# A change to a kernel

A Trainium2 kernel in raw Bass. Each change is traced through the code before it is run; then its result is given, and at the end why.

## The inputs

From the reference program:

~~~python
kernel_name = 'mk_vit_tower_cls_d2_tok_img1024_r4_761f64'
~~~

The reference program's inputs, by name, type and shape:

~~~text
x: float32 [16, 3, 96, 96]
cls_tok: float32 [1, 1, 256]
L0_tok_Wp: float32 [768, 256]
L0_tok_bp: float32 [256]
L0_tok_ln1_g: float32 [768]
L0_tok_ln1_b: float32 [768]
L0_tok_ln2_g: float32 [256]
L0_tok_ln2_b: float32 [256]
L0_attn_Wq: float32 [256, 256]
L0_attn_bq: float32 [256]
L0_attn_Wk: float32 [256, 256]
L0_attn_bk: float32 [256]
L0_attn_Wv: float32 [256, 256]
L0_attn_bv: float32 [256]
L0_attn_Wo: float32 [256, 256]
L0_attn_bo: float32 [256]
L0_ffn_centroids: float32 [8, 256]
L0_ffn_ln_g: float32 [8, 256]
L0_ffn_ln_b: float32 [8, 256]
L0_ffn_w1: float32 [8, 1024, 256]
L0_ffn_b1: float32 [8, 1024]
L0_ffn_w2: float32 [8, 256, 1024]
L0_ffn_b2: float32 [8, 256]
L1_attn_w_q: float32 [256, 256]
L1_attn_w_k: float32 [256, 256]
L1_attn_w_v: float32 [256, 256]
L1_attn_w_o: float32 [256, 256]
L1_ffn_router_w: float32 [256, 8]
L1_ffn_router_b: float32 [8]
L1_ffn_w1: float32 [8, 256, 2048]
L1_ffn_w2: float32 [8, 1024, 256]
~~~

## The kernel

This version passes the check below. Parts that the changes do not touch are left out, as marked.

~~~python
from contextlib import ExitStack
import numpy as np
import concourse.bass as bass
from concourse import mybir
P = 128
IMAGES, CHANNELS, SIDE, PATCH = 16, 3, 96, 16
GRID = SIDE // PATCH
SEQ = GRID * GRID + 1
TOKENS = IMAGES * SEQ
TILES = -(-TOKENS // P)
ROWS = TILES * P
D = 256
DC = D // P
PD = PATCH * PATCH * CHANNELS
PC = PD // P
HEADS, HD = 16, 16
PAIRS = IMAGES // 2
PW = 2 * SEQ
# ... lines 19 to 33 left out
SCALE = HD ** -0.5
# ... lines 35 to 43 left out
def constant_columns():
    p = np.arange(P)[:, None]
    token = np.arange(ROWS).reshape(TILES, P).T
# ... lines 47 to 57 left out
    tables = {
        "ident": np.eye(P),
# ... lines 60 to 66 left out
        "of_image": (image[:, :, None] == np.arange(IMAGES)).reshape(P, -1),
# ... lines 68 to 70 left out
        "first": (valid[:, :, None] * (EXPERTS - np.arange(EXPERTS))).reshape(P, -1),
        "full": np.broadcast_to(WIN * np.arange(1, 1 + SPILLS), (P, SPILLS)),
        "own_window": np.broadcast_to(WIN * own_block - 1, (P, EXPERTS)),
        "to_spill": np.broadcast_to(WIN * (STATIC - own_block), (P, EXPERTS)),
        "last_slot": WIN * LAST_BLOCK + p,
        "upto": np.broadcast_to(np.tril(np.ones((EXPERTS, EXPERTS))).reshape(-1), (P, EXPERTS * EXPERTS)),
        "slot": np.broadcast_to(1 + np.arange(WIN), (P, WIN)),
        "window": np.broadcast_to(np.arange(SPILLS + 2), (P, SPILLS + 2)),
    }
    row_tables = {
        "image_of": (flat // SEQ)[None, :] == np.arange(IMAGES)[:, None],
        "patch_row": np.pad(np.stack([(flat % SEQ == 0), (flat % SEQ != 0)]), ((0, IMAGES - 2), (0, 0))),
    }
    where, at = {}, 0
    for name, table in tables.items():
        where[name] = (at, at + table.shape[1])
        at += table.shape[1]
    join = lambda ts: np.concatenate([np.asarray(t, np.float32) for t in ts.values()], 1)
# ... lines 89 to 95 stand in the diff
            return ctx.enter_context(nc.sbuf_tensor(name, shape, dt))
        def sem(name):
            return ctx.enter_context(nc.semaphore(name))
        slots_in = nc.dram_tensor("slots_in", [SLOTS, D], F32)
        slots_out = nc.dram_tensor("slots_out", [SLOTS, D], F32)
        slot_row = nc.dram_tensor("slot_row", [P, TILES], F32)
        cst = sb("cst", [P, CONST.shape[1]])
        def table(name, rows=P):
            a, b = CONST_AT[name]
            return cst[0:rows, a:b]
        cst_rows = sb("cst_rows", CONST_ROWS.shape)
        image_of, patch_row = cst_rows[:, 0:ROWS], cst_rows[0:2, ROWS:2 * ROWS]
        ident = table("ident")
        identb = sb("identb", [P, P], BF16)
        causal_b = sb("causal_b", [P, 8 * SEQ], BF16)
        earlier_b = sb("earlier_b", [P, P], BF16)
        ones_b = sb("ones_b", [P, P], BF16)
        arena = sb("arena", [P, RING0 * SLOT0])
        late = arena[:, EARLY0 * SLOT0:]
        patches = late[:, 0:TILES * PD].rearrange("p (t d) -> p t d", d=PD)
        wide = late[:, TILES * PD:TILES * PD + IMAGES * D]
        rest = late[:, TILES * PD + IMAGES * D:]
        patchT = wide[:, 0:PC * ROWS].rearrange("p (t c n) -> p t c n", c=PC, n=P)
        vD = wide[0:PW].rearrange("p (i d) -> p i d", d=D)
        wp_s = sb("wp_s", [P, PC, D])
        ln1_s = sb("ln1_s", [P, 2, PC])
        sums_s = sb("sums_s", [2, D])
# ... lines 123 to 126 left out
        bp_s = sb("bp_s", [P, D])
# ... lines 128 to 173 left out
        qr, kr = (patches[:].rearrange("p t d -> p (t d)")[:, i * DC * ROWS:(i + 1) * DC * ROWS].rearrange("p (c n) -> p c n", n=ROWS)
# ... lines 175 to 205 left out
        wpg_s = rest[:, 0:PC * D].rearrange("p (c n) -> p c n", n=D)
# ... lines 207 to 218 left out
        psum = ctx.enter_context(nc.psum_tensor("psum", [P, 8, 512], F32))
        block = None
        S = {}
        def s(name):
            if name not in S:
                S[name] = sem(name)
            return S[name]
        class Chain:
            def __init__(self, eng, name):
                self.eng, self.sem, self.n, self.base = eng, s(name), 0, 0
            def __call__(self, ins):
                ins.then_inc(self.sem, 1)
                self.n += 1
                self.eng.wait_ge(self.sem, self.base + self.n)
            def post(self, ins):
                ins.then_inc(self.sem, 1)
                self.n += 1
                return self.n
            def until(self, ticket):
                self.eng.wait_ge(self.sem, ticket)
            def loop(self, index, per):
                self.start, self.per = self.n, per
                self.base = index * per
            def again(self, offset):
                self.n = self.start + offset
            def end(self, count):
                self.base, self.n = 0, self.start + count
# ... lines 246 to 258 stand in the diff
            sp.dma_start(cst[:, CONST_FIRST:], const[:, CONST_FIRST:]).then_inc(s("in_const"), 16)
            sp.dma_start(cst_rows[:, 0:ROWS], const_rows[:, 0:ROWS]).then_inc(s("in_const"), 16)
            sp.dma_start(wo0_s[:], wo0[:]).then_inc(s("in_attn0"), 16)
            sp.dma_start(bo0_s[:], bo0.rearrange("(a d) -> a d", a=1).to_broadcast([P, D])).then_inc(s("in_attn0"), 16)
            sp.dma_start(cent_s[:], cent[:]).then_inc(s("in_moe0"), 16)
            sp.dma_start(par_s[:, 0:EXPERTS, :], par_0.rearrange("e p n -> p e n")).then_inc(s("in_moe0"), 16)
            sp.dma_start(b2_last, b2_0[EXPERTS - 1:EXPERTS, :].to_broadcast([P, D])).then_inc(s("in_moe0"), 16)
            sp.dma_start(wa1_s[:], wa1[:]).then_inc(s("in_attn1"), 16)
            sp.dma_start(router_s[:], router[:]).then_inc(s("in_moe1"), 16)
            sp.dma_start(routerb_s[:], router_b.rearrange("(a d) -> a d", a=1).to_broadcast([P, EXPERTS])).then_inc(s("in_moe1"), 16)
        def loads_gpsimd(pool):
            pool.dma_start(cst_rows[0:2, ROWS:], const_rows[0:2, ROWS:]).then_inc(s("in_rows"), 16)
            pool.dma_start(cls_s[:], cls_ln2b[:]).then_inc(s("in_rows"), 16)
            for dst, src in ((bp_s, bp), (ln2g_s, ln2_g)):
                pool.dma_start(dst[:], src.rearrange("(a d) -> a d", a=1).to_broadcast([P, D])).then_inc(s("in_rows"), 16)
        def zeros_sync(sp):
            sp.wait_ge(s("zeros"), 1)
            for slots in (slots_in, slots_out):
                sp.dma_start(slots[:, :].rearrange("(w p) d -> p w d", p=P),
                             zero[:].rearrange("p (o d) -> p o d", o=1).to_broadcast([P, SLOTS // P, D])).then_inc(s("slots_zeroed"), 16)
# ... lines 279 to 304 left out
        def rows_scalar(act, layer):
            kind, dst = (1, xd) if layer == 0 else (0, x)
            act.wait_ge(s("shift_ready"), 1 + 2 * layer)
            for i in range(ON_SCALAR):
                nc.scalar.activation(dst[:, i, :], h[:, i, :], ACT.Identity, bias=shift_both[:, kind, i:i + 1],
                                     scale=rstd_both[:, kind, i:i + 1]).then_inc(s("rows_normed"), 1)
        EMBED_STAGES = [("patch", 0), ("weights", 0), ("y", 0), ("h", 0), ("y", 1), ("shift", 0), ("y", 2), ("h", 1), ("y", 3), ("shift", 1),
                        ("h", 2), ("y", 4), ("shift", 2), ("h", 3), ("h", 4), ("x", 3), ("x", 4)]
        EMBED_POWERS = [("patch", 0), ("patch", 1), ("y", 0), ("patch", 2), ("h", 0), ("patch", 3), ("y", 1), ("y", 2), ("patch", 4), ("h", 1),
                        ("y", 3), ("h", 2), ("y", 4), ("h", 3), ("h", 4)]
        POWERS_OF = {"patch": 0, "y": 1, "h": 2}
# ... lines 316 to 318 left out
        def embed_vector(dve, do):
# ... lines 320 to 325 left out
                return sc[:, i % 2, 0, 0:D]
            def mean_of(kind, i):
                return mv3[:, POWERS_OF[kind], i, 0:1]
            def rstd_of(kind, i):
                return rstd3[:, POWERS_OF[kind], i:i + 1]
            def statistics(kind, i, src, groups=1):
                width = src.shape[-1] // groups
                for g in range(groups):
                    counted = do.post(nc.vector.bn_stats(stats[:, i, g, :], src[:, g * width:(g + 1) * width]))
                do.until(counted)
                do(nc.vector.bn_aggr(mv3[:, POWERS_OF[kind], i, :], stats[:, i, 0:groups, :]))
                nc.vector.tensor_scalar(veps3[:, POWERS_OF[kind], i:i + 1], mv3[:, POWERS_OF[kind], i, 1:2], EPS, None,
                                        ALU.add).then_inc(s("veps_ready"), 1)
            def power_done(kind, i):
                dve.wait_ge(s("rstd_ready"), EMBED_POWERS.index((kind, i)) + 1)
            for stage, i in EMBED_STAGES:
                if stage == "patch":
                    dve.wait_ge(s(f"in_patch{i}"), 16)
# ... lines 344 to 363 stand in the diff
                elif stage == "h":
                    power_done("y", i)
                    do(nc.vector.tensor_tensor(rstd_of("y", i), rstd_of("y", i), table("is_patch")[:, i:i + 1], ALU.mult))
                    do(nc.vector.scalar_tensor_tensor(out=centred(i), in0=x[:, i, :], scalar=mean_of("y", i), in1=ln2g_s[:],
                                                      op0=ALU.subtract, op1=ALU.mult))
                    dve.wait_ge(s("cls_ps"), i + 1 + i % 2)
                    nc.vector.scalar_tensor_tensor(out=h[:, i, :], in0=centred(i), scalar=rstd_of("y", i), in1=row_bank(i),
                                                   op0=ALU.mult, op1=ALU.add).then_inc(s("h_made"), 1)
                    dve.wait_ge(s("h_made"), i + 1)
                    statistics("h", i, h[:, i, :])
                elif stage == "shift":
                    power_done("h", i)
                    nc.vector.scalar_tensor_tensor(out=shift3[:, i:i + 1], in0=rstd_of("h", i), scalar=-1.0, in1=mean_of("h", i),
                                                   op0=ALU.mult, op1=ALU.mult).then_inc(s("shift3_ready"), 1)
                else:
                    power_done("h", i)
                    nc.vector.tensor_scalar(x[:, i, :], h[:, i, :], mean_of("h", i), rstd_of("h", i),
                                            ALU.subtract, ALU.mult).then_inc(s("x_normed"), 1)
# ... lines 382 to 395 left out
        def embed_gpsimd(pool):
            pool.wait_ge(s("in_first"), 16)
            measured, varied = 0, 0
            for kind, i in EMBED_POWERS:
                k = POWERS_OF[kind]
                if kind == "patch" and i > 0:
                    varied += 1
                    pool.wait_ge(s("patch_var"), varied)
                    nc.gpsimd.tensor_scalar(veps3[:, k, i:i + 1], patch_var[:, i:i + 1], EPS, None, ALU.add).then_inc(s("pool_own"), 1)
                    pool.wait_ge(s("pool_own"), varied)
                else:
                    measured += 1
                    pool.wait_ge(s("veps_ready"), measured)
                nc.gpsimd.tensor_tensor(rstd3[:, k, i:i + 1], veps3[:, k, i:i + 1], table("minus_half")[:, 0:1],
                                        ALU.pow).then_inc(s("rstd_ready"), 1)
        def two_banks(c):
            b = 2 * (c % 2)
            return psum[:, b:b + 2, :].rearrange("p b n -> p (b n)")[:, 0:ROWS]
        def row_bank(i):
# ... lines 415 to 434 stand in the diff
                                     scale=rstd3[:, POWERS_OF["h"], i:i + 1]).then_inc(s("x_scaled"), 1)
        def constants_scalar(act):
            act.wait_ge(s("in_const"), 32)
            nc.scalar.activation(earlier_b[:], table("earlier"), ACT.Copy)
# ... lines 439 to 445 stand in the diff
            else:
                pe.wait_ge(s("x_normed"), i + 1 - EMBED_ON_SCALAR)
            for c in range(DC):
                last = nc.tensor.transpose(bank(turned_bank(i))[:, c * P:(c + 1) * P], x[:, i, c * P:(c + 1) * P], ident)
            last.then_inc(s("turned_ps"), 1)
        def turn_embedded_scalar(act, i):
            act.wait_ge(s("turned_ps"), i + 1)
            nc.scalar.activation(xT[:, :, i * P:(i + 1) * P], bank(turned_bank(i))[:, 0:DC * P].rearrange("p (c n) -> p c n", n=P),
# ... lines 454 to 469 stand in the diff
                    pe.wait_ge(s("in_rows"), 64)
# ... lines 471 to 493 stand in the diff
            for i in range(EMBED_ON_SCALAR):
                turn_embedded_tensor(pe, i)
        def turn_tensor(pe, i, layer):
            pe.wait_ge(s("h_added"), layer * TILES + i + 1)
            for c in range(DC):
                last = nc.tensor.transpose(psum[:, i, c * P:(c + 1) * P], h[:, i, c * P:(c + 1) * P], ident)
            last.then_inc(s("turned_ps"), 1)
        def turn_scalar(act, dst, turned):
            for i in range(TILES):
                act.wait_ge(s("turned_ps"), turned * TILES + i + 1)
                nc.scalar.activation(dst[:, :, i * P:(i + 1) * P], psum[:, i, 0:DC * P].rearrange("p (c n) -> p c n", n=P),
                                     ACT.Copy).then_inc(s("turned"), 1)
        swapped = patches[:].rearrange("p t d -> p (t d)")[:, 2 * DC * ROWS:2 * DC * ROWS + 4 * HALF].rearrange("p (s n) -> p s n", n=HALF)
        def bank(b, parts=P):
            return psum[0:parts, b, :]
        def keep_warm(pe, b, count):
            for _ in range(count):
                nc.tensor.matmul(bank(b)[:, 0:8 * SEQ], identb[:], causal_b[:], start=True, stop=True)
        def attention(layer):
# ... lines 513 to 521 left out
                return [("qk", g, c, half) for c in range(DC) for g in (Q, K)]
            by_key = [("t", p) for p in range(PAIRS)]
            if layer == 0:
                units = values[0:2] + queries_keys(0) + by_key[0:4] + values[2:4] + by_key[4:8] + queries_keys(1)
            else:
                units = values + queries_keys(0) + by_key + queries_keys(1)
            banks = 6 if layer == 0 else 8
            def read_count(upto, kind):
                return sum(unit[0] == kind for unit in units[:upto + 1])
            def unit_psum(n, parts=P):
                return psum[0:parts, unit_bank(n), :]
            def unit_bank(n):
                return 4 + n - LATE if layer == 0 and n >= LATE else n % banks
            LATE = len(units) - len(queries_keys(1))
            def project_tensor(pe, first=0, end=len(units)):
                for n in range(first, end):
                    unit = units[n]
                    if n >= banks and (layer == 1 or n < LATE + 2):
# ... lines 540 to 548 stand in the diff
                        turn_embedded_tensor(pe, 4)
                    if layer == 0 and n == 10:
                        pe.wait_ge(s("turned"), TILES)
                    if unit[0] == "t":
                        p = unit[1]
                        pe.wait_ge(s("v_read" + L), DC * (p // (PAIRS // 2) + 1))
                        for j in range(2):
                            for c in range(DC):
                                last = nc.tensor.transpose(
                                    unit_psum(n, PW)[:, j * D + c * P:j * D + (c + 1) * P],
                                    vT[:, c, 2 * p + j, :, :].rearrange("p o k -> p (o k)"), ident)
                    else:
                        _, g, c, half = unit
                        for k in range(DC):
                            last = nc.tensor.matmul(unit_psum(n)[:, 0:HALF], weights[:, k, g, c * P:(c + 1) * P],
                                                    src[:, k, half * HALF:(half + 1) * HALF], start=(k == 0), stop=(k == DC - 1))
                    last.then_inc(s("unit" + L), 1)
            def values_twice(c, half):
                return vT[:, c, half * IMAGES // 2:(half + 1) * IMAGES // 2, :, :]
            def twice(tokens):
                return tokens.rearrange("p (i o k) -> p i o k", o=1, k=SEQ).to_broadcast([P, IMAGES // 2, 2, SEQ])
# ... lines 570 to 580 left out
            def rotate_vector(dve, half):
                images = lambda a: a.rearrange("p (i k) -> p i k", k=SEQ)
                over_images = lambda name: table(name).rearrange("p (o k) -> p o k", o=1).to_broadcast([P, IMAGES // 2, SEQ])
# ... lines 584 to 608 left out
            def project_scalar(act):
                for n, unit in enumerate(units):
# ... lines 611 to 623 left out
                    if unit[0] == "t":
# ... lines 625 to 630 left out
                        nc.scalar.activation(vD[:, 2 * p:2 * p + 2, :], unit_psum(n, PW).rearrange("p (j d) -> p j d", d=D),
                                             ACT.Copy).then_inc(s("t_read" + L), 1)
            def scores_psum(buf):
                return psum[:, 2 * buf:2 * buf + 2, 0:8 * SEQ]
            def scores_tensor(pe, p, buf):
# ... lines 636 to 639 left out
                for c in range(DC):
                    columns = slice(c * 4 * SEQ, (c + 1) * 4 * SEQ)
                    for j in range(2):
                        rows = slice(64 * j, 64 * j + QPAD)
                        for r in range(2):
                            if layer == 0:
                                block = slice(64 * r, 64 * r + QPAD)
                                nc.tensor.matmul(bank(2 * buf + r)[rows, columns], identb[block, block], causal_b[block, columns],
                                                 start=True, stop=False)
                            last = nc.tensor.matmul(bank(2 * buf + r)[rows, columns], qW[64 * r:64 * r + 64, buf, c, j, :],
# ... lines 650 to 654 left out
            def turn_probs_tensor(pe, p, buf):
# ... lines 656 to 658 left out
                for g in range(8):
                    last = nc.tensor.transpose(bank(4 + g // 4, PW)[:, (g % 4) * P:(g % 4 + 1) * P],
                                               prob[:, buf, 2 * g:2 * g + 2, :].rearrange("p a k -> p (a k)"), ident)
                last.then_inc(s("pT_ps"), 1)
            def output_tensor(pe, p, buf):
                pe.wait_ge(s("pT_ready"), done + p + 1)
                pe.wait_ge(s("vM_ready"), done + p + 1)
                dst = bank(6 + buf)
                for g in range(8):
                    r, c, hp = g // 4, (g // 2) % 2, g % 2
                    row = 64 * r + 32 * hp
                    for j in range(2):
                        nc.tensor.matmul(dst[row:row + 32, c * PW + j * SEQ:c * PW + (j + 1) * SEQ],
                                         vM[:, buf, j, c * P + row:c * P + row + 32],
                                         pT[:, buf, g, 64 * j:64 * j + SEQ], start=True, stop=True, tile_position=(0, row))
                    last = nc.tensor.matmul(dst[row:row + 32, (DC + c) * PW:(DC + c + 1) * PW], table("head2", PW)[:, 0:2 * HD],
                                            pT[:, buf, g, :].rearrange("p (j q) -> p j q", j=2)[:, :, 0:SEQ],
                                            start=True, stop=True, tile_position=(0, row))
                last.then_inc(s("o_ps"), 1)
            def tensor(pe):
# ... lines 679 to 705 left out
                def finish(i):
# ... lines 707 to 709 left out
                    for c in range(DC):
                        if layer == 0:
                            last = nc.tensor.matmul(tile_bank(i), oT[:, c, i * P:(i + 1) * P], wo0_s[:, c, :], start=(c == 0), stop=(c == DC - 1))
                        else:
                            last = nc.tensor.transpose(tile_bank(i)[:, c * P:(c + 1) * P], oT[:, c, i * P:(i + 1) * P], ident)
# ... lines 715 to 726 left out
            def softmax_vector(dve, p, buf):
# ... lines 728 to 733 left out
                nc.vector.tensor_tensor(heads(sc[:, buf]), heads(scores_psum(buf)),
                                        smax[:, buf].rearrange("p r (n o) -> p r n o", o=1).to_broadcast([P, 2, 8, SEQ]),
                                        ALU.subtract).then_inc(s("sc_read"), 1)
            def output_vector(dve, p, buf):
                dve.wait_ge(s("o_ps"), done + p + 1)
                nc.vector.reciprocal(srec[:], bank(6 + buf)[:, DC * PW:2 * DC * PW]).then_inc(s("srec"), 1)
                dve.wait_ge(s("srec"), done + p + 1)
                dst = oT[:, :, bass.ds(p * PW, PW)]
                raw = bank(6 + buf)[:, 0:DC * PW].rearrange("p (c n) -> p c n", n=PW)
                rec = srec[:].rearrange("p (c n) -> p c n", n=PW)
                if layer == 0:
                    nc.vector.tensor_tensor(dst, raw, rec, ALU.mult).then_inc(s("o_read"), 1)
# ... lines 746 to 772 left out
            def spread_gpsimd(pool, p, buf):
# ... lines 774 to 777 left out
                for c in range(DC):
                    last = nc.gpsimd.tensor_tensor(
                        kM[:, buf, c, :, :, :],
                        kr[:, c, bass.ds(p * PW, PW)].rearrange("p (j o k) -> p j o k", o=1, k=SEQ).to_broadcast([P, 2, 4, SEQ]),
                        table("head4").rearrange("p (o a u) -> p o a u", o=1, u=1).to_broadcast([P, 2, 4, SEQ]), ALU.mult)
# ... lines 783 to 795 left out
            def mask_values_scalar(act, p, buf):
                act.wait_ge(s("o_read"), read + p - 1)
                of_heads = lambda a, odd: a.rearrange("p j (n a d) -> p (j n) a d", a=2, d=HD)[:, :, odd, :]
                for odd in range(2):
                    last = nc.scalar.activation(of_heads(vM[:, buf], odd), of_heads(vD[:, bass.ds(p * 2, 2), :], odd), ACT.Copy,
                                                scale=table("head2", PW)[:, odd * HD:odd * HD + 1])
                last.then_inc(s("vM_ready"), 1)
            def scalar(act):
                def step(p, buf):
# ... lines 805 to 807 left out
                    nc.scalar.activation(prob[:, buf].rearrange("p n k -> p (n k)"), sc[:, buf].rearrange("p r n -> p (r n)"), ACT.Exp,
                                         scale=SCALE if layer == 0 else qk_scale[:, 0:1]).then_inc(s("exp"), 1)
# ... lines 810 to 816 left out
                    nc.scalar.activation(pT[:, buf], psum[0:PW, 4:6, :].rearrange("p b (g n) -> p (b g) n", n=P),
                                         ACT.Copy).then_inc(s("pT_ready"), 1)
# ... lines 819 to 830 left out
        def moe(layer):
            L = f"_m{layer}"
            F1 = FF * (1 + layer)
            w1, w2 = (w1_0, w2_0) if layer == 0 else (w1_1, w2_1)
# ... lines 835 to 858 left out
            def logits_tensor(pe):
                def logits(i):
                    pe.wait_ge(s("turned"), (1 + layer) * TILES + i + 1)
                    for c in range(DC):
                        last = nc.tensor.matmul(bank(7)[:, i * EXPERTS:(i + 1) * EXPERTS], xT[:, c, i * P:(i + 1) * P],
# ... lines 864 to 873 left out
                ranks = bank(5)[:, 0:(TILES + 1) * EXPERTS]
                nc.tensor.matmul(ranks, earlier_b[:], hot[:].rearrange("p t e -> p (t e)"), start=True, stop=False)
                for u in range(TILES):
                    last = nc.tensor.matmul(ranks[:, (u + 1) * EXPERTS:].rearrange("p (t e) -> p t e", e=EXPERTS), ones_b[:],
                                            hot[:, u:u + 1, :].to_broadcast([P, TILES - u, EXPERTS]), start=False, stop=(u == TILES - 1))
                last.then_inc(s("ranks"), 1)
                keep_warm(pe, 4, 4)
            def route_vector(dve, do):
                T8 = [P, TILES, EXPERTS]
                per_expert = lambda a: a.rearrange("p (o e) -> p o e", o=1).to_broadcast(T8)
                per_row = lambda a: a.rearrange("p (t o) -> p t o", o=1).to_broadcast(T8)
# ... lines 885 to 887 left out
                logits = bank(7)[:, 0:TILES * EXPERTS].rearrange("p (t e) -> p t e", e=EXPERTS)
# ... lines 889 to 911 left out
                ranks = bank(5)[:, 0:TILES * EXPERTS].rearrange("p (t e) -> p t e", e=EXPERTS)
# ... lines 913 to 917 left out
                counts = bank(5)[:, TILES * EXPERTS:(TILES + 1) * EXPERTS]
                c5 = cmp[:, 0:EXPERTS * SPILLS].rearrange("p (e t) -> p e t", t=SPILLS)
                placed = do.post(nc.vector.tensor_tensor(mark, rank[:], per_expert(table("own_window")), ALU.add))
                do(nc.vector.tensor_tensor(c5, counts.rearrange("p (e o) -> p e o", o=1).to_broadcast([P, EXPERTS, SPILLS]),
                                           table("full").rearrange("p (o t) -> p o t", o=1).to_broadcast([P, EXPERTS, SPILLS]), ALU.is_gt))
                do(nc.vector.reduce_sum(nwin[:], c5, AX.X))
                c8 = cmp[:, EXPERTS * SPILLS:EXPERTS * (SPILLS + EXPERTS)].rearrange("p (e f) -> p e f", f=EXPERTS)
                do(nc.vector.tensor_tensor(c8, table("upto").rearrange("p (e f) -> p e f", f=EXPERTS),
                                           nwin[:].rearrange("p (o f) -> p o f", o=1).to_broadcast([P, EXPERTS, EXPERTS]), ALU.mult))
# ... lines 927 to 937 left out
            def tables_vector(dve, do):
                cw = cmp[:, 0:(SPILLS + 2) * EXPERTS].rearrange("p (w e) -> p w e", e=EXPERTS)
                do(nc.vector.tensor_tensor(cw, wend[:].rearrange("p (o e) -> p o e", o=1).to_broadcast([P, SPILLS + 2, EXPERTS]),
                                           table("window").rearrange("p (w o) -> p w o", o=1).to_broadcast([P, SPILLS + 2, EXPERTS]), ALU.is_le))
# ... lines 942 to 962 left out
            def route_scalar(act):
                rows_scalar(act, layer)
                if layer == 0:
                    act.wait_ge(s("shift_ready"), 2)
                    for i in range(TILES):
                        nc.scalar.activation(x[:, i, :], h[:, i, :], ACT.Identity, bias=shift_both[:, 0, i:i + 1],
                                             scale=rstd_both[:, 0, i:i + 1]).then_inc(s("skip_normed"), 1)
                act.wait_ge(s("gate_in"), 1 + layer)
                if layer == 0:
                    nc.scalar.activation(gate[:], gate[:], ACT.Exp, scale=-1.0).then_inc(s("gate_exp"), 1)
# ... lines 973 to 1007 left out
            def load_b2(sp, e, b):
                if layer == 0:
                    sp.dma_start(b2_s[:, b, :], b2_0[bass.ds(e, 1), :].to_broadcast([P, D])).then_inc(s(f"b2_in{b}"), 16)
            def weights_sync(sp):
# ... lines 1012 to 1019 left out
                sp.dma_start(slot_of_token, slot_row.rearrange("p t -> (p t)").rearrange("(a n) -> a n", a=1).to_broadcast([P, ROWS])).then_inc(s("row_in"), 16)
# ... lines 1021 to 1032 left out
                def load(w, u, b, slot, spilt):
# ... lines 1034 to 1036 left out
                    if layer == 0:
                        sp.wait_ge(s("hid_ready" + L), (w - 1) * FC)
                        sp.dma_start(par_s[:, EXPERTS if b == 1 else STATIC, :], par_0[bass.ds(e, 1), :, :].rearrange("e p n -> (e p) n")).then_inc(s(f"par_in{b}"), 16)
# ... lines 1040 to 1053 left out
            def turned_rows(b):
                return bank(7 * b)[:, 0:DC * P]
            def expert_tensor(pe):
# ... lines 1057 to 1063 left out
                def turn_rows(b, arrived, taken):
                    pe.wait_ge(s(f"xw_in{b}" + L), arrived)
                    pe.wait_ge(s("xwT_ready" + L), taken)
                    for c in range(DC):
                        last = nc.tensor.transpose(turned_rows(b)[:, c * P:(c + 1) * P], xw[:, b, c * P:(c + 1) * P], ident)
                    last.then_inc(s("xw_used" + L), 1)
                def hidden(rows, slot, hids):
                    w1v = w1_slot(slot).rearrange("p (k f) -> p k f", f=F1)
                    for f in range(FC):
# ... lines 1073 to 1076 left out
                        for part in range(1 + layer):
                            for k in range(DC):
                                last = nc.tensor.matmul(bank(1 + f % 4)[:, part * WIN:(part + 1) * WIN],
# ... lines 1080 to 1082 left out
                def output(into, slot, hids):
                    w2v = w2_slot(slot).rearrange("p (f n) -> p f n", n=D)
                    for f in range(FC):
                        pe.wait_ge(s("hid_ready" + L), hids + f + 1)
                        last = nc.tensor.matmul(bank(into)[:, 0:D], hid[:, f, :], w2v[:, f, :], start=(f == 0), stop=(f == FC - 1))
# ... lines 1088 to 1123 left out
                for i in range(TILES):
                    nc.tensor.matmul(bank(1 + i)[:, 0:D], in_last[:, i * P:(i + 1) * P], zw_last[:], start=True, stop=True).then_inc(s("y_moe"), 1)
            def expert_vector(dve, do):
# ... lines 1127 to 1139 left out
                def gated(b, acts):
                    for f in range(FC):
                        dve.wait_ge(s("act_ready" + L), acts + f + 1)
                        nc.vector.tensor_tensor(hid[:, f, :], bank(1 + f % 4)[:, WIN:2 * WIN], act_a[:, f % 2, :],
                                                ALU.mult).then_inc(s("hid_ready" + L), 1)
                def rows_back(b, done, stored_count, b2_count):
# ... lines 1146 to 1148 left out
                    if layer == 0:
                        dve.wait_ge(s(f"b2_in{b}"), b2_count)
                        nc.vector.tensor_tensor(zw[:, b, :], bank(5 + b)[:, 0:D], b2_s[:, b, :], ALU.add).then_inc(s("z_ready" + L), 1)
                    else:
                        nc.vector.tensor_copy(zw[:, b, :], bank(5 + b)[:, 0:D]).then_inc(s("z_ready" + L), 1)
# ... lines 1154 to 1192 left out
                if layer == 0:
                    dve.wait_ge(s("in_moe0"), 48)
                    nc.vector.tensor_tensor(zw_last[:], bank(0)[:, 0:D], b2_last, ALU.add).then_inc(s("z_last"), 1)
                else:
                    nc.vector.tensor_copy(zw_last[:], bank(0)[:, 0:D]).then_inc(s("z_last"), 1)
                    do.until(add_gathered(TILES - 1))
                return add_gathered
            def expert_scalar(act):
                def window(acts, done, gains):
                    for f in range(FC):
                        act.wait_ge(s("hid_ps" + L), acts + f + 1)
                        src = bank(1 + f % 4)[:, 0:WIN]
# ... lines 1205 to 1233 left out
        def weight_means_vector(dve):
            dve.wait_ge(s("wsum_ps"), 1)
            nc.vector.tensor_copy(wraw[:], bank(7)[:, 484:504]).then_inc(s("wraw"), 1)
        def weight_scales_vector(dve, do):
# ... lines 1238 to 1241 left out
            for a, columns in enumerate((cent_s, router_s)):
                nc.vector.tensor_tensor(columns[:], columns[:], wbar[:, a:a + 1, :].to_broadcast([P, DC, EXPERTS]),
# ... lines 1244 to 1257 left out
        def quant_weights_tensor(pe):
# ... lines 1259 to 1261 left out
            for a, columns in enumerate((cent_s, router_s)):
                for c in range(DC):
                    nc.tensor.matmul(bank(7)[:, 484 + a * EXPERTS:484 + (a + 1) * EXPERTS], table("ones"), columns[:, c, :],
                                     start=(c == 0), stop=(c == DC - 1))
            nc.tensor.matmul(bank(7)[:, 500:504], table("ones"), wsum[:], start=True, stop=True).then_inc(s("wsum_ps"), 1)
        def image_sums(kinds):
            return bank(7)[:, 0:kinds * IMAGES].rearrange("p (a m) -> p a m", m=IMAGES)
        def of_tokens_vector(dve, do, tag, kinds, into):
# ... lines 1270 to 1272 left out
            for a in range(kinds):
                last = do.post(nc.vector.tensor_tensor(picked[:, :, a, :], own, image_sums(kinds)[:, a:a + 1, :].to_broadcast([P, TILES, IMAGES]),
# ... lines 1275 to 1277 left out
        def gains_vector(dve, do, top, scale):
            do(nc.vector.tensor_tensor(amax[:], high[:], scale, ALU.mult))
# ... lines 1280 to 1283 left out
            return nc.vector.scalar_tensor_tensor(out=act_s[:], in0=act_s[:], scalar=top, in1=scale, op0=ALU.mult, op1=ALU.mult)
# ... lines 1285 to 1329 left out
        def out_statistics(dve, do, tiles):
            for i in tiles:
                dve.wait_ge(s("finished_a1"), i + 1)
                counted = do.post(nc.vector.bn_stats(stats[:, i, 0, :], tile_bank(i)))
                if i < 2:
                    do.post(nc.vector.tensor_reduce(high[:, i:i + 1], tile_bank(i), AX.X, ALU.max))
            return counted
        def quant_out_vector(dve, do):
# ... lines 1338 to 1345 left out
            extreme = lambda into, i, op: do.post(nc.vector.tensor_reduce(into[:, i:i + 1], tile_bank(i), AX.X, op))
# ... lines 1347 to 1365 left out
            round_vector(dve, do, "_o1", lambda i: nc.vector.tensor_scalar(z[:, i, :], tile_bank(i), tokstat[:, i, 0:1], act_s[:, i:i + 1],
                                                                          ALU.subtract, ALU.mult))
        def quant_tensor(pe, tag):
# ... lines 1369 to 1373 left out
            for a, values in enumerate(statistics):
                for i in range(TILES):
                    last = nc.tensor.matmul(image_sums(2)[:, a, :], values[:, i:i + 1].to_broadcast([P, P]),
# ... lines 1377 to 1379 left out
            if tag == "_x1":
                pe.wait_ge(s("spread"), 1)
                for i in range(TILES):
                    last = nc.tensor.transpose(two_banks(0)[:, i * P:(i + 1) * P], spread[:, i, :], ident)
                last.then_inc(s("invT_ps"), 1)
            for i in range(TILES):
# ... lines 1386 to 1388 left out
                for c in range(DC):
                    last = nc.tensor.transpose(turned_bf16(i)[:, c * P:(c + 1) * P], xqb[:, i, c * P:(c + 1) * P], identb[:])
# ... lines 1391 to 1393 left out
        def turned_bf16(i):
            return psum[:, 5 + i % 2, :].bitcast(BF16)[:, 0:DC * P]
        def centre_rows_scalar(act):
            for i in range(TILES):
                act.wait_ge(s("row_mean"), i + 1)
                nc.scalar.activation(x[:, i, :], h[:, i, :], ACT.Identity, bias=mv[:, i, 0:1], scale=-1.0).then_inc(s("centred_rows"), 1)
        def quant_scalar(act, tag):
            def scaled(i):
                if tag == "_x1":
                    made = nc.scalar.activation(z[:, i, :], x[:, i, :], ACT.Copy, scale=act_s[:, i:i + 1])
                else:
                    made = nc.scalar.activation(z[:, i, :], tile_bank(i), ACT.Identity, bias=shift_both[:, 0, i:i + 1], scale=act_s[:, i:i + 1])
                made.then_inc(s("scaled" + tag), 1)
            def channel_major(i):
                act.wait_ge(s("xqT_ps" + tag), i + 1)
                nc.scalar.activation(xTb[:, :, i * P:(i + 1) * P], turned_bf16(i).rearrange("p (c n) -> p c n", n=P),
                                     ACT.Copy).then_inc(s("xqT" + tag), 1)
            act.wait_ge(s("gain" + tag), 1)
            scaled(1)
            if tag == "_x1":
                nc.scalar.activation(spread[:], inv_s[:].rearrange("p (t o) -> p t o", o=1).to_broadcast([P, TILES, P]),
                                     ACT.Copy).then_inc(s("spread"), 1)
            scaled(3)
            for i in range(TILES):
                channel_major(i)
                if i == 0 and tag == "_x1":
                    act.wait_ge(s("invT_ps"), 1)
                    nc.scalar.activation(invT[:], two_banks(0), ACT.Copy).then_inc(s("invT_ready"), 1)
# ... lines 1422 to 1475 left out
        def _(pe):
# ... lines 1477 to 1487 left out
            for i in range(TILES):
                pe.wait_ge(s("xqT_o1"), i + 1)
                for c in range(DC):
                    last = nc.tensor.matmul(tile_bank(i), xTb[:, c, i * P:(i + 1) * P], wq1_s[:, c, 3, :], start=(c == 0), stop=(c == DC - 1))
# ... lines 1492 to 1495 left out
        def _(dve):
            do = Chain(dve, "dve_own")
            embed_vector(dve, do)
            def add_projection(i):
                dve.wait_ge(s("finished_a0"), i + 1)
                return nc.vector.tensor_tensor(h[:, i, :], tile_bank(i), h[:, i, :], ALU.add)
# ... lines 1502 to 1507 left out
            def add_expert(i):
                do.until(add_gathered(i))
                dve.wait_ge(s("y_moe"), i + 1)
                return nc.vector.scalar_tensor_tensor(out=h[:, i, :], in0=bank(1 + i)[:, 0:D], scalar=gate[:, i:i + 1], in1=h[:, i, :],
# ... lines 1512 to 1517 left out
            def add_projection1(i):
                dve.wait_ge(s("y_attn1"), i + 1)
                return nc.vector.scalar_tensor_tensor(out=h[:, i, :], in0=tile_bank(i), scalar=rsmall[:, i:i + 1], in1=h[:, i, :],
# ... lines 1521 to 1524 left out
            for i in range(TILES):
                dve.wait_ge(s("y_moe"), TILES + i + 1)
                nc.vector.scalar_tensor_tensor(out=h[:, i, :], in0=bank(1 + i)[:, 0:D], scalar=gate[:, i:i + 1], in1=h[:, i, :],
                                               op0=ALU.mult, op1=ALU.add).then_inc(s("out_ready"), 1)
def kernel(**inputs):
    import concourse.bacc as bacc
    from concourse.bass_utils import run_bass_kernel_spmd
    a = {k: np.asarray(v) for k, v in inputs.items()}
    def rows(w):
        return w.reshape(w.shape[0] // P, P, *w.shape[1:]).swapaxes(0, 1)
    def col(v):
        return v.reshape(-1, P).T
    patches = a["x"].reshape(IMAGES, CHANNELS, GRID, PATCH, GRID, PATCH).transpose(0, 2, 4, 3, 5, 1).reshape(IMAGES, SEQ - 1, PD)
    xp = np.zeros((ROWS, PD), np.float32)
    xp[:TOKENS].reshape(IMAGES, SEQ, PD)[:, 1:] = patches
    wq, wk, wv = a["L0_attn_Wq"], a["L0_attn_Wk"], a["L0_attn_Wv"]
    bq, bk, bv = a["L0_attn_bq"], a["L0_attn_bk"], a["L0_attn_bv"]
    e1 = a["L0_ffn_w1"].transpose(0, 2, 1).reshape(EXPERTS, DC, P, FF).transpose(0, 2, 1, 3)
    e2 = a["L0_ffn_w2"].transpose(0, 2, 1).reshape(EXPERTS, FC, P, D).transpose(0, 2, 1, 3)
    f1 = a["L1_ffn_w1"].reshape(EXPERTS, DC, P, 2 * FF).transpose(0, 2, 1, 3)
    f2 = a["L1_ffn_w2"].reshape(EXPERTS, FC, P, D).transpose(0, 2, 1, 3)
# ... lines 1546 to 1552 stand in the diff
        "bp": a["L0_tok_bp"],
        "ln2_g": a["L0_tok_ln2_g"],
        "const": CONST,
        "const_rows": CONST_ROWS,
        "wa0": np.stack([rows(w.T) for w in (wq, wk, wv)], 2),
        "ba0": np.stack([col(b) for b in (bq, bk, bv)], 1),
        "wo0": rows(a["L0_attn_Wo"].T),
        "bo0": a["L0_attn_bo"],
        "cent": rows(a["L0_ffn_centroids"].T),
        "w1_0": e1.reshape(EXPERTS, P, DC * FF),
        "w2_0": e2.reshape(EXPERTS, P, FC * D),
        "par_0": np.concatenate([by_expert(a["L0_ffn_ln_g"]), by_expert(a["L0_ffn_ln_b"]), by_expert(a["L0_ffn_b1"])], 2),
        "b2_0": a["L0_ffn_b2"],
        "wa1": np.stack([rows(a[f"L1_attn_w_{n}"].T) for n in "qkvo"], 2),
        "router": rows(a["L1_ffn_router_w"]),
        "router_b": a["L1_ffn_router_b"],
        "w1_1": f1.reshape(EXPERTS, P, DC * 2 * FF),
        "w2_1": f2.reshape(EXPERTS, P, FC * D),
# ... lines 1571 to 1578 left out
    vit_tower(nc, *args.values(), out)
    got = run_bass_kernel_spmd(nc, [arrays], core_ids=[0])
    return got.results[0]["out"].reshape(IMAGES, SEQ, D)
~~~

## The check

Each version is built for the chip and then run in the instruction-level simulator with its race detector on. The run must end, and the outputs must be finite and agree with the reference within bounds. A version can fail by a data race, a semaphore race, a deadlock, NaN or inf, wrong values, a read of memory that it has not written, or a refusal by the build. The simulator fills memory that was never written with NaN and refuses most reads of bytes that still belong to an earlier tile.

## Change 1, to the kernel above

~~~diff
--- before.py
+++ after.py
@@ -89,7 +89,7 @@
     return join(tables), join(row_tables), where
 CONST, CONST_ROWS, CONST_AT = constant_columns()
 CONST_FIRST = P + 2 * TILES
-def vit_tower(nc, xp, xpT, cls_ln2b, Wp, ln1, bp, ln2_g, const, const_rows, wa0, ba0, wo0, bo0, cent, w1_0, w2_0, par_0, b2_0,
+def vit_tower(nc, xp, cls_ln2b, Wp, ln1, bp, ln2_g, const, const_rows, wa0, ba0, wo0, bo0, cent, w1_0, w2_0, par_0, b2_0,
               wa1, router, router_b, w1_1, w2_1, out):
     with ExitStack() as ctx:
         def sb(name, shape, dt=F32):
@@ -246,13 +246,11 @@
         for name in ("dve_own", "act_own", "pool_own"):
             s(name)
         def loads(sp):
+            sp.dma_start(cst[:, 0:CONST_FIRST], const[:, 0:CONST_FIRST]).then_inc(s("in_first"), 16)
+            sp.dma_start(patches[:, 0, :], xp[:, 0, :]).then_inc(s("in_patch0"), 16)
             sp.dma_start(wp_s[:], Wp[:]).then_inc(s("in_embed"), 16)
             sp.dma_start(ln1_s[:], ln1[:]).then_inc(s("in_embed"), 16)
-            sp.dma_start(patches[:, 0, :], xp[:, 0, :]).then_inc(s("in_patch0"), 16)
-            sp.dma_start(cst[:, 0:CONST_FIRST], const[:, 0:CONST_FIRST]).then_inc(s("in_first"), 16)
-            sp.dma_start(patchT[:, 0], xpT[:, 0]).then_inc(s("in_turned0"), 16)
             for i in range(1, TILES):
-                sp.dma_start(patchT[:, i], xpT[:, i]).then_inc(s(f"in_patch{i}"), 16)
                 sp.dma_start(patches[:, i, :], xp[:, i, :]).then_inc(s(f"in_patch{i}"), 16)
             sp.dma_start(wa0_s[:], wa0[:]).then_inc(s("in_attn0"), 16)
             sp.dma_start(ba0_s[:], ba0[:]).then_inc(s("in_attn0"), 16)
@@ -344,20 +342,20 @@
                     statistics("patch", i, patches[:, i, :], groups=3)
                 elif stage == "weights":
                     dve.wait_ge(s("sums_ps"), 1)
-                    nc.vector.tensor_copy(sums_s[:], bank(4, 2)[:, 0:D]).then_inc(s("sums"), 1)
+                    nc.vector.tensor_copy(sums_s[:], bank(0, 2)[:, 0:D]).then_inc(s("sums"), 1)
                     dve.wait_ge(s("sums_ps"), 2)
                     for c in range(PC):
                         dve.wait_ge(s("wpg_ready"), c + 1)
-                        nc.vector.scalar_tensor_tensor(out=wpg_s[:, c, :], in0=bank(3)[:, 0:D], scalar=-1.0 / PD, in1=wpg_s[:, c, :],
+                        nc.vector.scalar_tensor_tensor(out=wpg_s[:, c, :], in0=bank(1)[:, 0:D], scalar=-1.0 / PD, in1=wpg_s[:, c, :],
                                                        op0=ALU.mult, op1=ALU.add).then_inc(s("wp_centred"), 1)
                     dve.wait_ge(s("in_rows"), 64)
                     dve.wait_ge(s("sums_ps"), 3)
-                    nc.vector.tensor_tensor(bp_s[:], bank(2)[:, 0:D], bp_s[:], ALU.add).then_inc(s("bias_row"), 1)
+                    nc.vector.tensor_tensor(bp_s[:], bank(5)[:, 0:D], bp_s[:], ALU.add).then_inc(s("bias_row"), 1)
                     dve.wait_ge(s("bias_row"), 1)
                 elif stage == "y":
                     power_done("patch", i)
                     dve.wait_ge(s("y_ps"), i + 1)
-                    nc.vector.scalar_tensor_tensor(out=x[:, i, :], in0=tile_bank(i), scalar=rstd_of("patch", i), in1=bp_s[:],
+                    nc.vector.scalar_tensor_tensor(out=x[:, i, :], in0=y_bank(i), scalar=rstd_of("patch", i), in1=bp_s[:],
                                                    op0=ALU.mult, op1=ALU.add).then_inc(s("y_read"), 1)
                     dve.wait_ge(s("y_read"), i + 1)
                     statistics("y", i, x[:, i, :])
@@ -415,20 +413,40 @@
             return psum[:, 5 + (i + 1) // 2, (i + 1) % 2 * D:(i + 1) % 2 * D + D]
         def tile_bank(i):
             return psum[:, i, 0:D]
+        def y_bank(i):
+            return psum[:, i % 2, 0:D]
+        TURN = PC // 2
+        def patch_bank(g):
+            return psum[:, 2 + g % 3, 0:TURN * P]
+        def patch_part(g):
+            return patchT[:, g // 2, g % 2 * TURN:(g % 2 + 1) * TURN, :]
         def embed_scalar(act, do):
             junk = prob[:].rearrange("p b n k -> p (b n k)")[:, 0:PD]
-            act.wait_ge(s("in_embed"), 32)
-            for c in range(PC):
-                nc.scalar.activation(wpg_s[:, c, :], wp_s[:, c, :], ACT.Copy, scale=ln1_s[:, 0, c:c + 1]).then_inc(s("wpg_ready"), 1)
-            act.wait_ge(s("in_first"), 16)
-            nc.scalar.activation(identb[:], ident, ACT.Copy)
-            for i in range(1, TILES):
-                act.wait_ge(s(f"in_patch{i}"), 32)
+            def turn_copies(i):
+                for g in (2 * i, 2 * i + 1):
+                    act.wait_ge(s("patchT_ps"), g + 1)
+                    nc.scalar.activation(patch_part(g), patch_bank(g).rearrange("p (c n) -> p c n", n=P), ACT.Copy).then_inc(s("patchT"), 1)
+            def variance(i):
+                act.wait_ge(s(f"in_patch{i}"), 16)
                 do(nc.scalar.activation(junk, patches[:, i, :], ACT.Copy, accum_out=patch_sum[:, i:i + 1]))
                 do(nc.scalar.activation(patch_mean[:, i:i + 1], patch_sum[:, i:i + 1], ACT.Copy, scale=-float(PD) ** -1.5))
                 nc.scalar.activation(junk, patches[:, i, :], ACT.Square, bias=patch_mean[:, i:i + 1], scale=float(PD) ** -0.5,
                                      accum_out=patch_var[:, i:i + 1]).then_inc(s("patch_var"), 1)
                 act.wait_ge(s("patch_var"), i)
+            turn_copies(0)
+            act.wait_ge(s("in_embed"), 32)
+            for c in range(PC):
+                nc.scalar.activation(wpg_s[:, c, :], wp_s[:, c, :], ACT.Copy, scale=ln1_s[:, 0, c:c + 1]).then_inc(s("wpg_ready"), 1)
+            turn_copies(1)
+            variance(1)
+            turn_copies(2)
+            act.wait_ge(s("in_first"), 16)
+            nc.scalar.activation(identb[:], ident, ACT.Copy)
+            turn_copies(3)
+            variance(2)
+            turn_copies(4)
+            variance(3)
+            variance(4)
             for i in range(EMBED_ON_SCALAR):
                 act.wait_ge(s("shift3_ready"), i + 1)
                 nc.scalar.activation(x[:, i, :], h[:, i, :], ACT.Identity, bias=shift3[:, i:i + 1],
@@ -439,7 +457,7 @@
             nc.scalar.activation(ones_b[:], table("ones"), ACT.Copy)
             nc.scalar.activation(causal_b[:], table("causal"), ACT.Copy).then_inc(s("identb_ready"), 1)
         def turned_bank(i):
-            return i if i < 3 else 10 - i
+            return 2 + i if i < 3 else 10 - i
         def turn_embedded_tensor(pe, i):
             if i < EMBED_ON_SCALAR:
                 pe.wait_ge(s("x_scaled"), i + 1)
@@ -454,16 +472,13 @@
                                  ACT.Copy).then_inc(s("turned"), 1)
         def embed_tensor(pe):
             def embed(i):
-                if i == 0:
-                    pe.wait_ge(s("in_turned0"), 16)
-                else:
-                    pe.wait_ge(s(f"in_patch{i}"), 32)
-                if i == 2:
-                    pe.wait_ge(s("bias_row"), 1)
+                pe.wait_ge(s("patchT"), 2 * i + 2)
+                if i >= 2:
+                    pe.wait_ge(s("y_read"), i - 1)
                 for c in range(PC):
                     if i == 0:
                         pe.wait_ge(s("wp_centred"), c + 1)
-                    last = nc.tensor.matmul(tile_bank(i), patchT[:, i, c, :], wpg_s[:, c, :], start=(c == 0), stop=(c == PC - 1))
+                    last = nc.tensor.matmul(y_bank(i), patchT[:, i, c, :], wpg_s[:, c, :], start=(c == 0), stop=(c == PC - 1))
                 last.then_inc(s("y_ps"), 1)
             def row_constants(i):
                 if i == 0:
@@ -471,23 +486,36 @@
                 nc.tensor.matmul(row_bank(i), patch_row[:, i * P:(i + 1) * P], cls_s[:],
                                  start=True, stop=True).then_inc(s("cls_ps"), 1)
             def on_all_partitions(row):
-                nc.tensor.matmul(bank(3 - row)[:, 0:D], ident[0:2, row:row + 1].to_broadcast([2, P]), sums_s[:],
+                nc.tensor.matmul(bank(1 + 4 * row)[:, 0:D], ident[0:2, row:row + 1].to_broadcast([2, P]), sums_s[:],
                                  start=True, stop=True).then_inc(s("sums_ps"), 1)
+            def turn(i):
+                pe.wait_ge(s(f"in_patch{i}"), 16)
+                for g in (2 * i, 2 * i + 1):
+                    if g >= 3:
+                        pe.wait_ge(s("patchT"), g - 2)
+                    for c in range(TURN):
+                        n = g % 2 * TURN + c
+                        last = nc.tensor.transpose(patch_bank(g)[:, c * P:(c + 1) * P], patches[:, i, n * P:(n + 1) * P], ident)
+                    last.then_inc(s("patchT_ps"), 1)
             pe.wait_ge(s("zeros"), 1)
             for _ in range(WARM_MATMULS // 2):
                 nc.tensor.matmul(psum[:, 7, 0:D], zero[:, 0:P], zero[:], start=True, stop=True)
+            pe.wait_ge(s("in_first"), 16)
+            turn(0)
             pe.wait_ge(s("in_embed"), 32)
             for c in range(PC):
-                last = nc.tensor.matmul(bank(4, 2)[:, 0:D], ln1_s[:, :, c], wp_s[:, c, :],
+                last = nc.tensor.matmul(bank(0, 2)[:, 0:D], ln1_s[:, :, c], wp_s[:, c, :],
                                         start=(c == 0), stop=(c == PC - 1))
             last.then_inc(s("sums_ps"), 1)
             row_constants(0)
-            pe.wait_ge(s("in_first"), 16)
             pe.wait_ge(s("sums"), 1)
             on_all_partitions(0)
             on_all_partitions(1)
+            turn(1)
             for i in range(TILES):
                 embed(i)
+                if i + 2 < TILES:
+                    turn(i + 2)
                 if i < 2:
                     row_constants(2 * i + 1)
                     row_constants(2 * i + 2)
@@ -540,9 +568,8 @@
                         kind = units[n - banks][0]
                         pe.wait_ge(s(f"{kind}_read" + L), read_count(n - banks, kind))
                     if layer == 0 and n == 0:
+                        pe.wait_ge(s("y_read"), TILES)
                         pe.wait_ge(s("turned"), 3)
-                    if layer == 0 and n in (3, 4):
-                        pe.wait_ge(s("y_read"), n + 1)
                     if layer == 0 and n == 6:
                         pe.wait_ge(s("h_made"), TILES)
                         turn_embedded_tensor(pe, 3)
@@ -1546,7 +1573,6 @@
     by_expert = lambda v: v.reshape(EXPERTS, -1, P).transpose(0, 2, 1)
     arrays = {
         "xp": rows(xp),
-        "xpT": xp.reshape(TILES, P, PC, P).transpose(3, 0, 2, 1),
         "cls_ln2b": np.stack([a["cls_tok"].reshape(D), a["L0_tok_ln2_b"]]),
         "Wp": rows(a["L0_tok_Wp"]),
         "ln1": np.stack([col(a["L0_tok_ln1_g"]), col(a["L0_tok_ln1_b"])], 1),
~~~

### Trace

1. Hunks in order.
- Signature: `xpT` dropped.
- `loads`: order changed. `in_first` and `in_patch0` go first, there is no `patchT` DMA and no `in_turned0`, and each `in_patch{i}` now totals 16.
- DVE: sums are read from bank 0, the broadcast rows from banks 1 and 5, and y from `y_bank(i)` = bank i%2.
- ACT: `turn_copies`, `variance`, `patch_bank(g)` = bank 2+g%3, and a new issue order. `turned_bank` becomes 2,3,4,7,6.
- PE: `turn(i)` is added. `embed` waits on `patchT` and `y_read` (the `bias_row` wait is gone), and sums and rows go to the new banks.
- `project_tensor`: `y_read` TILES at n==0 replaces the waits at n=3,4.
- Host: `"xpT"` removed.

2. Sizes. TOKENS = 592, TILES = 5, ROWS = 640, PD = 768, PC = 6, TURN = 3. `patch_bank` covers 384 fp32 = 1536 B, inside one 2 KiB bank. `patchT` takes 3840 of the 4096 columns of `wide`. g runs 0..9, and `patch_part(9)` is `patchT[:, 4, 3:6, :]`. All shapes are in range.

3. Is the layout the same as that of `xpT`? The old host array was `reshape(TILES, P, PC, P).transpose(3, 0, 2, 1)`: [d in chunk, tile, chunk, token]. The transpose of `patches[:, i, n * P:(n + 1) * P]` ([token, d]) is [d, token], stored at chunk n = g%2*3+c. For g=3: tile 1, chunks 3..5, and `patch_part(3)` is tile 1, 3:6. The layouts agree. Source and `ident` are fp32, the output is fp32 PSUM, and the copy out is on ScalarE, which may read PSUM.

4. Are the transpose inputs loaded? `pe.wait_ge(s("in_first"), 16)` precedes `turn(0)` and covers `ident`, the first P columns of `cst`. `turn(i)` waits for `in_patch{i}` at 16, which is now the whole of the one DMA on that semaphore. `variance(i)` also waits for 16. The padding rows come as zeros from `xp`, so no NaN enters a transpose.

5. Patch bank reuse. g=3 returns to bank 2 and waits `patchT` >= 1, which is g=0 copied. g=5 (bank 4) waits 3, g=2 copied. g=9 (bank 2) waits 7, g=6 copied. ACT copies in ascending g, and the count rises by one per copy, attached to it. Each bank's reader is done before its next writer, so neither overwriting nor a bank collision arises. g=0..2 have fresh banks; the warm matmuls use bank 7.

6. Reads of `patchT` by `embed(i)`: `pe.wait_ge(s("patchT"), 2 * i + 2)` gives 2, 4, 6, 8, 10, both halves of tile i each time.

7. Banks 0 and 1. Sums go to bank 0 and DVE reads them into `sums_s`; PE waits `sums` >= 1, so `embed(0)` into bank 0 is later than that read. Bank 1 holds row 0, and DVE reads it for six chunks while `embed(0)` writes bank 0. `embed(1)` writes bank 1 only after PE has passed `wp_centred` >= 6 in `embed(0)`, which follows the last such read. `embed(2)`, (3) and (4) wait `y_read` 1, 2 and 3: exactly the reads of y0, y1 and y2 from the same banks.

8. Bank 5 is shared: `row_bank(0)` is columns 256:512 and row 1 is columns 0:256. Does the second `start=True` damage the first? `row_constants(0)` is issued first and is a complete single matmul. The PSUM page of the Trainium skill says such a start clears bits over the bank, not data, so the columns survive. DVE reads bank 5 after `sums_ps` >= 3, the later of the two writes, and reads `row_bank(0)` at h0 later still. PE's next write there is unit 5. That is behind `turned` >= 3, which rests on `x_scaled`, `shift3_ready`, and so on h0 having finished. The lost `bias_row` wait guarded old bank 2, where y2 went; now y2 goes to bank 0, so nothing needs it.

9. Banks 6 and 7: `row_constants` 1,2 and 3,4 are issued in trips 0 and 1. DVE waits `i + 1 + i % 2` = 3 for h1 and 5 for h3, so both halves are written before either is read.

10. Could the new order deadlock? ACT first does `turn_copies(0)`, needing g=0,1 from `turn(0)`, which waits on DMAs and, ahead of them on PE, on `zeros`, raised by DVE before any wait. Then `wpg_ready` 1..6. PE: sums, rows, `turn(1)` (`patchT` >= 1), `embed(0)` (`wp_centred`, fed by ACT and DVE), `turn(2)` (g=5 needs 3, from `turn_copies(1)`), `embed(1)`, `turn(3)` (g=7 needs 5). ACT `variance(1)` needs only its DMA. `variance(2)` sits behind `turn_copies(3)`, needing g=7, which PE reaches with no `y_read` wait.

11. The GpSimd queue: patch2 precedes h0's power, and patch3 precedes y1's. `variance(3)` is behind `turn_copies(4)`, behind `turn(4)`, behind `embed(2)`, which needs `y_read` >= 1. DVE's y0 needs only the patch0 power and `y_ps` 1. So patch3 arrives. `embed(3)` needs y1 read: DVE reaches it after h0, whose power y0 needs patch1 only. `embed(4)` needs y2 read, which needs patch2 and `y_ps` 3. y4 needs patch4, from `variance(4)`, which has no further PE wait. No cycle exists.

12. Turned banks. `turn_embedded_tensor(0)` writes bank 2, where g=9 was; `embed(4)` already waited `patchT` >= 10, so banks 2,3,4 are all drained. At n==0, `y_read` >= 5 and `turned` >= 3 free banks 0,1 and 2..4 for units 0..4. PE has issued all five embeds before, so that wait can be met. The removed waits at n=3,4 guarded y3 and y4 in old banks 3 and 4, now covered by `y_read` 5. Bank 7 for tile 3 is still behind `h_made` TILES.

13. `qr`, `kr` overlay `patches`, and PE now reads `patches` too. All `turn` transposes precede the units on PE, and the tensor engine page of the Trainium skill states that MATMULs complete in program order, so a consumer of a unit result is after them. `vD` over `patchT` comes from the "t" units, after every embed likewise.

14. Host and signature drop `xpT` at the same position, so `*args.values()` stays aligned in the printed part; the lines that build `args` are left out. ACT's `junk` chain in `variance` keeps its `do` and `patch_var` waits.

15. Weighing: no fault was found. The riskiest new access is the reuse of banks 2..4 between transposes and ACT copies, closed by `pe.wait_ge(s("patchT"), g - 2)` and, for the later turned tiles, by the wait for 10 in `embed(4)`. The version is expected to pass.

Verdict before the run: it passes the check (chance of passing: 91 in 100).

### Result

The version passed the check. It also gave the right result on a Trainium2 chip.

## Why change 1 passed

A near version failed with a data race:

~~~text
PsumBankConflict: PSUM bank conflict (core 0): PE WRITE(psum) and the earlier DVE READ(psum) both use PSUM bank 0, partitions 0-31, and nothing orders them: the earlier instruction is DVE instruction #127 and engine PE is only synchronized with DVE instructions through #126.
Prior Instruction I-4536 : DVE TensorTensor wait:S[finished_a0]>=1 out=[dt.float32@h_set:[[1280, 128], [1, 256]]] in=[dt.float32@psum_set:[[4096, 128], [1, 256]], dt.float32@h_set:[[1280, 128], [1, 256]]] op=AluOpType.add  update:S[h_added]++1
[cut]
~~~

From that version to this one:

~~~diff
--- before.py
+++ after.py
@@ -356,5 +356,5 @@
                     power_done("patch", i)
                     dve.wait_ge(s("y_ps"), i + 1)
-                    nc.vector.scalar_tensor_tensor(out=x[:, i, :], in0=tile_bank(i), scalar=rstd_of("patch", i), in1=bp_s[:],
+                    nc.vector.scalar_tensor_tensor(out=x[:, i, :], in0=y_bank(i), scalar=rstd_of("patch", i), in1=bp_s[:],
                                                    op0=ALU.mult, op1=ALU.add).then_inc(s("y_read"), 1)
                     dve.wait_ge(s("y_read"), i + 1)
@@ -413,4 +413,6 @@
             return psum[:, 5 + (i + 1) // 2, (i + 1) % 2 * D:(i + 1) % 2 * D + D]
         def tile_bank(i):
+            return psum[:, i, 0:D]
+        def y_bank(i):
             return psum[:, i % 2, 0:D]
         TURN = PC // 2
@@ -477,5 +479,5 @@
                     if i == 0:
                         pe.wait_ge(s("wp_centred"), c + 1)
-                    last = nc.tensor.matmul(tile_bank(i), patchT[:, i, c, :], wpg_s[:, c, :], start=(c == 0), stop=(c == PC - 1))
+                    last = nc.tensor.matmul(y_bank(i), patchT[:, i, c, :], wpg_s[:, c, :], start=(c == 0), stop=(c == PC - 1))
                 last.then_inc(s("y_ps"), 1)
             def row_constants(i):
~~~

The change packs the five embedding outputs into two PSUM banks through a new helper, `y_bank(i)`, which returns `psum[:, i % 2, 0:D]`. That reuse is safe only because `embed(i)` waits `pe.wait_ge(s("y_read"), i - 1)` from i = 2 on. `tile_bank(i)` stays `psum[:, i, 0:D]`, one bank per tile, because `finish(i)`, `add_projection`, `out_statistics`, `quant_out_vector`, `quant_scalar` and the layer 1 output matmuls also use it, and none of them is ordered by `y_read`.

The near version folded `tile_bank` itself to `i % 2`. Its message names a DVE add that waits `finished_a0` >= 1, reads PSUM and updates `h_added`. This is `add_projection(0)` reading bank 0. The PE write is not named. It is likely the output-projection matmul of `finish(2)`, which `i % 2` also puts in bank 0. PE was synchronized with DVE only through #126, one instruction short of that read at #127.

The deciding rule comes from the message: two engines' accesses to one bank and quadrant need an order. The Trainium skill's PSUM page states the same for the chip. In this version tiles 0 and 2 of the projection sit in banks 0 and 2, so the pair does not meet.

The trace in hindsight. The forecast was right. Step 7 decided the two-bank reuse: `embed(2)`, (3) and (4) wait `y_read` 1, 2 and 3, the reads of y0, y1 and y2. Steps 5, 8, 11 and 12 recount correctly (g=9 in bank 2 waits 7). One check is missing: the trace never asks whether later users of `tile_bank` keep five separate banks, which is where the near version broke. The pass settles step 14's doubt about the left-out lines that build `args`, and agrees with the deadlock tracing in steps 10 and 11.

To carry over. When a change makes one phase reuse fewer PSUM banks, list every other user of the bank helper it edits or replaces, and check that each one either keeps its old banks or is ordered after the earlier reader, by its own wait or by one already passed.
